# A change to a kernel

A Trainium2 kernel in raw Bass. Each change is traced through the code before it is run; then its result is given, and at the end why.

## The inputs

The reference program's inputs, by name, type and shape:

~~~text
L0_attn_u: float32 [2, 512, 256]
L0_attn_in_proj_kernel: float32 [256, 1288]
L0_attn_conv1d_weight: float32 [768, 4]
L0_attn_conv1d_bias: float32 [768]
L0_attn_dt_bias: float32 [8]
L0_attn_A_log: float32 [8]
L0_attn_D: float32 [8]
L0_attn_norm_weight: float32 [512]
L0_attn_out_proj_kernel: float32 [512, 256]
L0_ffn_in_gamma: float32 [256]
L0_ffn_in_beta: float32 [256]
L0_ffn_agg_w: float32 [256, 256]
L0_ffn_agg_b: float32 [256]
L0_ffn_pn_gamma: float32 [256]
L0_ffn_pn_beta: float32 [256]
L0_ffn_d1_w: float32 [256, 1024]
L0_ffn_d1_b: float32 [1024]
L0_ffn_d2_w: float32 [1024, 256]
L0_ffn_d2_b: float32 [256]
L0_ffn_bc_w: float32 [256, 256]
L0_ffn_bc_b: float32 [256]
L0_ffn_gate_w: float32 [256, 256]
L0_ffn_gate_b: float32 [256]
L0_ffn_out_gamma: float32 [256]
L0_ffn_out_beta: float32 [256]
~~~

## The kernel

This version passes the check below. Parts that the changes do not touch are left out, as marked.

~~~python
from contextlib import ExitStack
import concourse.bass as bass
from concourse import mybir
F32 = mybir.dt.float32
BF16 = mybir.dt.bfloat16
F32R = mybir.dt.float32r
AX = mybir.AxisListType
ALU = mybir.AluOpType
ACT = mybir.ActivationFunctionType
P = 128
def macaron_program(nc: bass.Bass, a, out):
    NB, L, D = a["u"].shape
    KT = D // P
    NT = NB * L // P
    NC = L // P
    DI, CW = a["out_proj"].shape[0], a["conv_w"].shape[1]
    NH = a["D"].shape[0]
# ... lines 18 to 21 left out
    H = a["d1_w"].shape[1]
    HT = H // P
    STEPS = 4
    PAIRS = NT // 2
    LAST = [NC * (b + 1) - 1 for b in range(NB)]
    ORDER = [3, 0, 7, 1, 2, 4, 5, 6]
    EPS_LN, EPS_FFN = 1e-5, 1e-6
    with ExitStack() as ctx:
        def sb(name, shape, dt=F32):
            return ctx.enter_context(nc.sbuf_tensor(name, shape, dt))
        def sem(name):
            return ctx.enter_context(nc.semaphore(name))
# ... lines 34 to 37 left out
        bank = [x[:, :] for x in banks]
        x_sb = [sb(f"x{n}", [P, NT, D]) for n in range(3)]
        x_sb.append(x_sb[0])
        xn = sb("xn", [P, NT, D])
        NI = a["in_proj"].shape[1]
        with ExitStack() as in_proj_only:
            xnT = in_proj_only.enter_context(nc.sbuf_tensor("xnT", [P, 2, KT, NT * P], F32R))
            w_in = in_proj_only.enter_context(nc.sbuf_tensor("w_in", [P, 2, KT, NI], F32R))
# ... lines 46 to 63 left out
        ones_r = sb("ones_r", [P, P], F32R)
        mhalf = sb("mhalf", [P, 1])
        w_out = sb("w_out", [P, XT, D])
        w_gate = sb("w_gate", [P, KT, D])
# ... lines 68 to 72 left out
        gate_b_parts = sb("gate_b_parts", [P, D], F32R)
        gam = sb("gam", [P, D])
        bet = sb("bet", [P, D])
# ... lines 76 to 86 left out
        def col(name):
            g, at, n = row_at[name]
            return cols[g][:, at:at + n]
# ... lines 90 to 100 left out
        LN_TILES = [g[1] for g in LN]
# ... lines 102 to 134 left out
        c1 = sb("c1", [P, HT])
        c1_half = sb("c1_half", [P, HT])
# ... lines 137 to 148 left out
        raw = [flat_xc[:, q * KT * H // 2:(q + 1) * KT * H // 2] for q in range(4)]
        xnT1 = flat_xc[:, 2 * KT * H:2 * KT * H + KT * NT * P].rearrange("p (t n) -> p t n", t=KT)
        AT_IN, AT_MEAN, AT_VAR, AT_DOWN, HW = 0, 8, 24, 32, 8
        def part(q, c):
            w = (w_d1, w_d2)[q // 2][:, c, :, :].rearrange("p t n -> p (t n)")
            n = KT * H // 2
            return w[:, q % 2 * n:(q % 2 + 1) * n]
# ... lines 156 to 176 left out
        raw_in = E_Sd[:, 0:KT * NI].rearrange("p (t n) -> p t n", t=KT)
# ... lines 178 to 181 left out
        after = sb("after", [P, P])
# ... lines 183 to 188 left out
        w_rest = [xt[:, 2 * q:2 * q + 2, :].rearrange("p t n -> p (t n)") for q in range(4)]
# ... lines 190 to 195 left out
        ld_xl, ld_agg, ld_gate, ld_bc, ld_aff, ld_head, ld_in, ld_conv, ld_out = map(
            sem, "ld_xl ld_agg ld_gate ld_bc ld_aff ld_head ld_in ld_conv ld_out".split())
        ld_rows = [sem(f"ld_rows{g}") for g in range(2)]
        ld_x = [sem(f"ld_x{b}") for b in range(NB)]
        ld_d = [sem(n) for n in ("ld_d1_first", "ld_d1_second", "ld_d2_first", "ld_d2_second")]
        consts_zeroed, consts_done, gamma_ready, beta_ready, out_scaled = map(
            sem, "consts_zeroed consts_done gamma_ready beta_ready out_scaled".split())
        rows_T, cols_ready = map(sem, "rows_T cols_ready".split())
        bn_done, ag_done, ve_done, rstd_done, nb_done, nb_in_done, xn_first, xn_mamba, xn2_done, xnn_done = map(
            sem, "bn_done ag_done ve_done rstd_done nb_done nb_in_done xn_first xn_mamba xn2_done xnn_done".split())
        last_ve_done, last_rstd_done = map(sem, "last_ve_done last_rstd_done".split())
# ... lines 207 to 213 stand in the diff
            sem, "last_ps agg_ps c0_done th0_done mean0_ps mu_done".split())
        th_done, sq_done, sq_left, sq_lo, t_left, t_lo, mean_ps, moments_done, m2_done, vs_done, rs_done, gWm_done, hc_done = map(
            sem, "th_done sq_done sq_left sq_lo t_left t_lo mean_ps moments_done m2_done vs_done rs_done gWm_done hc_done".split())
        c1_ps, gW_done, c1_done, h_ps, hs_done, hb_done, gelu_done, h_left, h_lo = map(
            sem, "c1_ps gW_done c1_done h_ps hs_done hb_done gelu_done h_left h_lo".split())
        d2_ps, rep_done, bc_ps, bc_b_done = map(sem, "d2_ps rep_done bc_ps bc_b_done".split())
        ob_done, o_done, og_done, xb_first, xb_done, x_done = map(sem, "ob_done o_done og_done xb_first xb_done x_done".split())
        dt_ps, dt_v, dt_n, dt_e, dt_l, dt_done, ea_done, dA_done, cs_ps, cs_done, rest_done, exps_done, wd_done = map(
            sem, "dt_ps dt_v dt_n dt_e dt_l dt_done ea_done dA_done cs_ps cs_done rest_done exps_done wd_done".split())
        proj_ps, tap0_done, conv_done, xc_done, z_ps, sz_done = map(
            sem, "proj_ps tap0_done conv_done xc_done z_ps sz_done".split())
        ones_r_done, gate_b_done, rows_zeroed = map(sem, "ones_r_done gate_b_done rows_zeroed".split())
        row_of, csT_ps, cs_hi_done, cs_rows_done, mov_done, stat_done = map(
            sem, "row_of csT_ps cs_hi_done cs_rows_done mov_done stat_done".split())
        seg_ready, E_done, M_done, G_ps, Bt_ps, Bt_done = map(
            sem, "seg_ready E_done M_done G_ps Bt_ps Bt_done".split())
# ... lines 230 to 268 left out
        def _(sp):
            def load_rows(g, names):
                for name in names:
                    _, at, n = row_at[name]
# ... lines 273 to 299 left out
        def _(pool):
# ... lines 301 to 312 left out
            def inv_root(dst, src, n):
                return pool.tensor_tensor(dst, src, mhalf[:, 0:1].to_broadcast([P, n]), ALU.pow)
            def ln_rstd(k):
                pool.wait_ge(ve_done, k + 1)
                n = slice(bn_before[k], bn_before[k + 1])
                inv_root(rstd[:, n], ve[:, n], len(LN_TILES[k])).then_inc(rstd_done, 1)
            def thought_rstd(n):
                pool.wait_ge(vs_done, n + 2)
                inv_root(rs[:, :], vs[:, :], NB).then_inc(rs_done, 1)
            def add_beta(x, part):
                pool.wait_ge(beta_ready, 1)
# ... lines 324 to 344 stand in the diff
                pool.tensor_tensor(seg_mov[:, g, :, :], cs_rows[:, g, :].unsqueeze(1).to_broadcast([P, NH, P]),
                                   head_of_row[:, :].unsqueeze(2).to_broadcast([P, NH, P]), ALU.mult).then_inc(mov_done, 1)
            def seg_stationary(g):
# ... lines 348 to 350 left out
                pool.tensor_tensor(seg_stat[:, QT * g:QT * (g + 1), :], cs_hi[:, g, :].bitcast(F32).unsqueeze(1).to_broadcast([P, QT, P]),
                                   tile_of_row[:, :].unsqueeze(2).to_broadcast([P, QT, P]), ALU.mult).then_inc(stat_done, 1)
            def per_head(dst, src, w):
                return pool.tensor_tensor(dst.rearrange("p (h q) -> p h q", h=NH), src.rearrange("p (h q) -> p h q", h=NH),
                                          w.unsqueeze(2).to_broadcast([P, NH, HD]), ALU.mult)
# ... lines 356 to 363 left out
            def scale_w_out():
                pool.wait_ge(ld_out, 16)
                pool.wait_ge(cols_ready, 2)
                for t in range(XT):
                    pool.tensor_scalar(w_out[:, t, :], w_out[:, t, :], col("norm_w")[:, t:t + 1], None, ALU.mult).then_inc(out_scaled, 1)
# ... lines 369 to 380 left out
            def tile_beta(p):
                pool.wait_ge(xn2_done, p + 1)
                add_beta(x_sb[2], slice(ORDER[p], ORDER[p] + 1))
            def add_xn2(p):
# ... lines 385 to 403 stand in the diff
            x_scaled(1)
            seg_stationary(0)
            seg_stationary(1)
# ... lines 407 to 461 left out
        def _(act):
            for name in ("pn_gamma", "pn_beta"):
                _, at, n = row_at[name]
# ... lines 465 to 467 left out
            def turn(r, g):
                n = PAIRS * r + g
                act.wait_ge(xnT_ps, n + 1)
                dst, done = (xnT1, xnT_done) if r == 0 else (xnT[:, 0, :, :], xnT_hi)
                act.activation(dst[:, :, 2 * P * g:2 * P * (g + 1)], bank[n % 2].rearrange("p (t n) -> p t n", t=KT),
                               ACT.Copy).then_inc(done, 1)
            def gate(i):
                act.wait_ge(gate_ps, i + 1)
                act.activation(sg[:, i, :], bank[(2, 3, 6, 7)[i % 4]][:, 0:D], ACT.Tanh, scale=0.5).then_inc(sg_done, 1)
# ... lines 477 to 491 left out
            def in_hi(t):
                act.wait_ge(ld_in, 16)
                act.activation(w_in[:, 0, t, :], raw_in[:, t, :], ACT.Copy).then_inc(w_in_hi, 1)
            def first_pair(g):
                at = bn_before[g]
                act.wait_ge(nb_in_done, g + 1)
                for n, i in enumerate(PAIR[g]):
                    act.activation(xn[:, i, :], x_sb[0][:, i, :], ACT.Identity, bias=nb_in[:, i:i + 1], scale=rstd[:, at + n:at + n + 1])\
                       .then_inc(xn_first, 1)
            def halve_affine():
                act.wait_ge(ld_aff, all_of(2))
                act.activation(gam[:, :], gam[:, :], ACT.Copy, scale=0.5).then_inc(gamma_ready, 1)
                act.activation(bet[:, :], bet[:, :], ACT.Copy, scale=0.5).then_inc(beta_ready, 1)
            act.wait_ge(consts_zeroed, 6)
            act.activation(warm[:, :], mhalf[:, :], ACT.Gelu).then_inc(warm_done, 1)
            act.activation(ones_r[:, :], ones[:, :], ACT.Copy).then_inc(ones_r_done, 1)
# ... lines 508 to 511 left out
            hi(2)
            hi(3)
            mid(2)
# ... lines 515 to 530 stand in the diff
                for n, i in enumerate(PAIR[g]):
                    act.wait_ge(nb_done, g + 1)
                    act.activation(xn[:, i, :], x_sb[1][:, i, :], ACT.Identity, bias=nb[:, i:i + 1], scale=rstd[:, at + n:at + n + 1])\
                       .then_inc(xn_mamba, 1)
            def tap0(n):
# ... lines 536 to 541 left out
                act.activation(cv[:, n % 3, :], bank[(2, 3, 4)[n % 3]], ACT.Identity,
                               bias=col("conv_b")[:, ct:ct + 1], scale=conv_w[:, ct, CW - 1:CW]).then_inc(tap0_done, 1)
# ... lines 544 to 581 left out
            def evac_xnT2(p):
# ... lines 583 to 586 left out
                act.activation(xnT2[:, p % 2, :, :], bank[1][:, 0:D].rearrange("p (t n) -> p t n", t=KT), ACT.Copy)\
                   .then_inc(xnT2_done, 1)
            def gate2(p):
                act.wait_ge(gate2_ps, p + 1)
                act.activation(sg[:, ORDER[p], :], bank[2 + p % 2][:, 0:D], ACT.Tanh, scale=0.5).then_inc(sg2_done, 1)
            def square(p):
                i = ORDER[p]
                act.wait_ge(u_done, p + 1)
                if p >= 1:
# ... lines 596 to 609 stand in the diff
            normalise_pair(1)
            turn(1, 0)
            turn(1, 1)
# ... lines 613 to 617 left out
            turn(1, 2)
# ... lines 619 to 622 left out
            turn(1, 3)
# ... lines 624 to 705 left out
        def _(pe):
# ... lines 707 to 709 left out
            def turn_rows(g):
                pe.wait_ge(ld_rows[g], all_of(len(ROWS[g])))
                pe.transpose(bank[g][:, 0:n_rows[g]], rows[g], ident[0:n_rows[g], 0:n_rows[g]]).then_inc(rows_T, 1)
            def after_last_reader(b, kind, n):
                uses = BANK_USES[b]
                at = uses.index((kind, n))
                if at > 0:
                    last, m = uses[at - 1]
                    pe.wait_ge(*{"turn": (xnT_lo, m + 1), "x": (xt_done, m + 1), "sums": (cs_rows_done, 1), "z": (sz_done, m + 1),
                                 "state": (S_done, m + 1), "G": (M_done, m + 1), "yoff": (yo_done, offs(m) + 1), "y": (yd_done, m + 1),
                                 "u": (uT_done, m + 1), "out": (x2_done, m + 1), "xn": (xnT2_done, m + 1)}[last])
            def turn(r, g):
                n = PAIRS * r + g
                if r == 1:
                    after_last_reader(g % 2, "turn", g)
                if 2 <= n < PAIRS + 2:
                    pe.wait_ge(xnT_done, n - 1)
                if r == 1:
                    pe.wait_ge(xn_mamba, 2 * g + 2)
                else:
                    pe.wait_ge(xn_first, 2 * g + 2)
                for i in PAIR[g]:
                    for t in range(KT):
# ... lines 733 to 740 stand in the diff
                elif i == 2:
# ... lines 742 to 753 stand in the diff
                pe.wait_ge(xl_done, 1)
                for t in range(KT):
                    last = average(AT_MEAN, t, xcol[:, t, :])
                last.then_inc(xl_ps, 1)
                turn_rows(0)
# ... lines 759 to 770 left out
            def thought_agg(f):
# ... lines 772 to 778 left out
                for m in range(KT):
                    at = m * (NB + 1)
                    for t in range(KT):
                        last = pe.matmul(bank[4][:, at:at + width], w_agg[:, t, m * P:(m + 1) * P], xg[:, t, 0:width],
                                         start=(t == 0), stop=(t == KT - 1))
                last.then_inc(agg_ps, 1)
            def first_mean(f):
                pe.wait_ge(th0_done, NB + f)
# ... lines 787 to 799 stand in the diff
                if n == 0:
                    pe.wait_ge(centre_done, 4)
                    pe.wait_ge(rows_zeroed, 3)
# ... lines 803 to 823 stand in the diff
                    for t in range(KT):
                        pe.matmul(both[:, m * 3 * NB:(m + 1) * 3 * NB], centre[:, 0 if t == m else 1, :], T_high[:, t, 0:3, :], start=False, stop=False)
            def down(f, s):
# ... lines 827 to 833 stand in the diff
                            last = pe.matmul(bank[5][:, AT_DOWN + m * 3 * NB:AT_DOWN + (m + 1) * 3 * NB], w_d2[:, c, t, m * P:(m + 1) * P],
                                             H_high[:, t, :, :], start=False, stop=(m == KT - 1 and c == 2 and t == HT - 1))
                last.then_inc(d2_ps, 1)
            def spread_bias(f):
                pe.wait_ge(ld_bc, all_of(2))
# ... lines 839 to 869 stand in the diff
                    dst = bank[5][:, i * 2 * NH:(i + 1) * 2 * NH]
                    for t in range(KT):
                        pe.matmul(dst, xnT[:, 0, t, tok], w_in[:, :, t, base:base + NH], start=(t == 0), stop=False)
                        last = pe.matmul(dst[:, 0:NH], xnT[:, 1, t, tok], w_in[:, 0, t, base:base + NH], start=False, stop=(t == KT - 1))
                    last.then_inc(dt_ps, 1)
            PARTS = ((0, 0), (0, 1), (1, 0))
            def project(n):
                b, ct = divmod(n, CT)
                if n < 2:
                    pe.wait_ge(sg_done, 5 + n)
                elif n == 2:
# ... lines 881 to 887 stand in the diff
                        last = pe.matmul(bank[(2, 3, 4)[n % 3]], w_in[:, w, t, DI + ct * P:DI + (ct + 1) * P], xnT[:, x, t, b * L:(b + 1) * L],
                                         start=(t == 0 and w + x == 0), stop=(t == KT - 1 and w == 1))
                last.then_inc(proj_ps, 1)
            def gate_z(n):
# ... lines 892 to 898 stand in the diff
                    for x, w in PARTS:
                        last = pe.matmul(bank[6 + n % 2], xnT[:, x, t, i * P:(i + 1) * P], w_in[:, w, t, 0:DI],
# ... lines 901 to 989 left out
            def gate2(p):
# ... lines 991 to 995 left out
                dst = bank[2 + p % 2][:, 0:D]
                for t in range(KT):
# ... lines 998 to 1012 stand in the diff
            turn(1, 1)
            dt_products((2 * 0, 2 * 0 + 1))
# ... lines 1015 to 1019 left out
            turn(1, 2)
# ... lines 1021 to 1023 left out
            turn(1, 3)
# ... lines 1025 to 1145 left out
        def _(dve):
            def ln_stats(k, src, wait):
                tiles = LN_TILES[k]
                at = bn_before[k]
                for n, i in enumerate(tiles):
                    wait(i)
                    dve.bn_stats(bn[:, at + n, :], src(n, i)).then_inc(bn_done, 1)
                for n, i in enumerate(tiles):
                    dve.wait_ge(bn_done, at + n + 1)
                    dve.bn_aggr(mv[:, at + n, :], bn[:, at + n, :]).then_inc(ag_done, 1)
                dve.wait_ge(ag_done, bn_before[k + 1])
                dve.tensor_scalar(ve[:, at:bn_before[k + 1]], mv[:, at:bn_before[k + 1], 1], LN_EPS[k], None, ALU.add).then_inc(ve_done, 1)
            def normalise(k, n, src, dst):
                at = bn_before[k] + n
                return dve.tensor_scalar(dst, src, mv[:, at, 0:1], rstd[:, at:at + 1], ALU.subtract, ALU.mult)
            wide = lambda v: v.unsqueeze(2).to_broadcast([P, v.shape[1], NB])
            def without_high(q, at, to):
                dve.wait_ge(w_hi, q + 1)
                if q < KT:
                    dve.scalar_tensor_tensor(out=w_rest[q][:, at:to], in0=raw[q][:, at:to], scalar=col("pn_gamma")[:, q:q + 1],
# ... lines 1166 to 1174 stand in the diff
                dve.wait_ge(cols_ready, g + 1)
            over_t = lambda v: v.unsqueeze(1).to_broadcast([P, KT, NB])
            agg_out = bank[4][:, 0:KT * (NB + 1)].rearrange("p (t c) -> p t c", t=KT)
            def centring():
                dve.wait_ge(consts_done, 3)
                dve.tensor_copy(ident_b[:, :], ident[:, :]).then_inc(centre_done, 1)
                dve.tensor_tensor(centre[:, 0, :], ident[:, :], avg[:, :], ALU.subtract).then_inc(centre_done, 1)
                dve.tensor_scalar(centre[:, 1, :], avg[:, :], -1.0, None, ALU.mult).then_inc(centre_done, 1)
                dve.tensor_copy(centre[:, 2, :], avg[:, :]).then_inc(centre_done, 1)
            def last_columns():
# ... lines 1185 to 1188 left out
                dve.tensor_tensor(xc_col[:, :, :], xcol[:, :, :], over_t(bank[5][:, AT_MEAN:AT_MEAN + NB]), ALU.subtract).then_inc(xl_done, 1)
# ... lines 1190 to 1192 left out
                dve.tensor_tensor(xg[:, :, 0:NB], xc_col[:, :, :], wide(col("in_gamma")), ALU.mult).then_inc(xg_done, 1)
                dve.tensor_copy(xg[:, :, NB:NB + 1], col("in_beta").unsqueeze(2)).then_inc(beta_in_done, 1)
                dve.wait_ge(xl_ps, 3)
                dve.tensor_scalar(vs[:, :], bank[5][:, AT_VAR:AT_VAR + NB], 1.0 + EPS_FFN, EPS_LN * EPS_FFN, ALU.mult, ALU.add).then_inc(vs_done, 1)
            def d2_bias():
                dve.tensor_copy(d2b[:, :, 0, :], wide(col("d2_b"))).then_inc(d2b_done, 1)
                dve.wait_ge(d2b_done, 1)
                dve.tensor_tensor(d2b[:, :, 1, :], d2b[:, :, 0, :], d2b_high[:, :, 0, :], ALU.subtract).then_inc(d2b_done, 1)
                dve.wait_ge(d2b_done, 2)
                dve.tensor_tensor(d2b[:, :, 2, :], d2b[:, :, 1, :], d2b_high[:, :, 1, :], ALU.subtract).then_inc(d2b_done, 1)
            def first_thought():
                dve.wait_ge(agg_ps, 1)
                dve.tensor_tensor(c0[:, :], agg_out[:, :, NB], col("agg_b"), ALU.add).then_inc(c0_done, 1)
                dve.wait_ge(c0_done, 1)
                dve.wait_ge(rs_done, 1)
# ... lines 1208 to 1218 stand in the diff
            def thought_centred(f):
                dve.wait_ge(mean0_ps, f + 1)
                mean = bank[5][:, AT_MEAN:AT_MEAN + NB]
                dve.tensor_tensor(T[:, :, 0, :], th[:, f, :, :], over_t(mean), ALU.subtract).then_inc(th_done, 1)
                dve.tensor_copy(mu[:, 0, :], mean).then_inc(mu_done, 1)
            def thoughts(f, s):
                return (STEPS + 1) * f + s + 1
            def step_parts(f, s):
                n = STEPS * f + s
                now = T[:, :, 0, :]
                dve.wait_ge(th_done, thoughts(f, s))
                dve.tensor_tensor(T[:, :, 1, :], now, T_high[:, :, 0, :], ALU.subtract).then_inc(t_left, 1)
                dve.tensor_tensor(T[:, :, 4, :], now, now, ALU.mult).then_inc(sq_done, 1)
                dve.wait_ge(t_left, n + 1)
                dve.tensor_tensor(T[:, :, 2, :], T[:, :, 1, :], T_high[:, :, 1, :], ALU.subtract).then_inc(t_lo, 1)
# ... lines 1234 to 1237 left out
            def step_mean(f, s):
# ... lines 1239 to 1247 left out
                dve.scalar_tensor_tensor(out=vs[:, :], in0=moments[:, 1, :], scalar=EPS_FFN, in1=m2[:, :], op0=ALU.add,
                                         op1=ALU.subtract).then_inc(vs_done, 1)
            def step_shift(n):
                dve.wait_ge(moments_done, n + 1)
                dve.wait_ge(gW_done, 1)
                dve.tensor_tensor(gWm[:, :, :], gW[:, :].unsqueeze(2).to_broadcast([P, HT, NB]),
                                  moments[:, 0, :].unsqueeze(1).to_broadcast([P, HT, NB]), ALU.mult).then_inc(gWm_done, 1)
            def step_sum(n):
                dve.wait_ge(h_ps, n + 1)
                hidden = bank[4][:, 0:HT * HW].rearrange("p (m r) -> p m r", m=HT)[:, :, 0:3 * NB]
                dve.tensor_reduce(hs[:, :, :], hidden.rearrange("p m (c j) -> p m j c", c=3), AX.X, ALU.add).then_inc(hs_done, 1)
                if n == 0:
                    dve.tensor_copy(gW[:, :], bank[4][:, 0:HT * HW].rearrange("p (m r) -> p m r", m=HT)[:, :, 3 * NB]).then_inc(gW_done, 1)
                    step_shift(0)
            def step_hidden(n):
# ... lines 1263 to 1268 stand in the diff
                for b in range(NB):
                    dve.scalar_tensor_tensor(out=hb[:, :, b], in0=hc[:, :, b], scalar=rs[:, b:b + 1], in1=c1[:, :], op0=ALU.mult,
                                             op1=ALU.add).then_inc(hb_done, 1)
            def step_gelu(n):
                dve.wait_ge(gelu_done, n + 1)
                dve.tensor_tensor(Hh[:, :, 1, :], Hh[:, :, 0, :], H_high[:, :, 0, :], ALU.subtract).then_inc(h_left, 1)
                dve.wait_ge(h_left, n + 1)
                dve.tensor_tensor(Hh[:, :, 2, :], Hh[:, :, 1, :], H_high[:, :, 1, :], ALU.subtract).then_inc(h_lo, 1)
            def step_end(f, s):
                n = STEPS * f + s
# ... lines 1279 to 1281 left out
            def repeat_thought(f):
                dve.wait_ge(th_done, thoughts(f, STEPS))
                dve.wait_ge(mu_done, thoughts(f, STEPS))
                mean = mu[:, STEPS % 2, :]
                for b in range(NB):
                    dve.tensor_scalar(th_rep[:, :, b, :], T[:, :, 0, b].unsqueeze(2).to_broadcast([P, KT, P]), mean[:, b:b + 1], 0.5,
                                      ALU.add, ALU.mult).then_inc(rep_done, 1)
            def gated(i):
                b = i // NC
                dve.scalar_tensor_tensor(out=o[:, i, :], in0=sg[:, i, :], scalar=1.0, in1=bank[4][:, b * D:(b + 1) * D],
                                         op0=ALU.add, op1=ALU.mult).then_inc(ob_done, 1)
            def out_centred(k):
                dve.wait_ge(gamma_ready, 1)
                for n, i in enumerate(LN_TILES[k]):
                    dve.scalar_tensor_tensor(out=o[:, i, :], in0=o[:, i, :], scalar=mv[:, bn_before[k] + n, 0:1], in1=gam[:, :],
                                             op0=ALU.subtract, op1=ALU.mult).then_inc(og_done, 1)
            def out_added(before, k):
# ... lines 1299 to 1305 stand in the diff
            def centred_2(p):
                i, at = ORDER[p], bn_before[OUT2[p // 2]] + p % 2
                dve.scalar_tensor_tensor(out=o[:, i, :], in0=o[:, i, :], scalar=mv[:, at, 0:1], in1=gam[:, :],
                                         op0=ALU.subtract, op1=ALU.mult).then_inc(og_done, 1)
            def added_2(p):
                i, at = ORDER[p], bn_before[OUT2[p // 2]] + p % 2
# ... lines 1312 to 1314 left out
                dve.scalar_tensor_tensor(out=x_sb[3][:, i, :], in0=o[:, i, :], scalar=rstd[:, at:at + 1],
                                         in1=x_sb[2][:, i, :], op0=ALU.mult, op1=ALU.add).then_inc(x_done, 1)
            tiles_of = lambda t: lambda n, i: t[:, i, :]
            x = x_sb[0]
            def first_bn(i):
                dve.wait_ge(ld_x[i // NC], 16)
                dve.bn_stats(bn[:, i, :], x[:, i, :]).then_inc(bn_done, 1)
            def first_ve(g):
                for i in PAIR[g]:
                    dve.wait_ge(bn_done, i + 1)
                    dve.bn_aggr(mv[:, i, :], bn[:, i, :]).then_inc(ag_done, 1)
                dve.wait_ge(ag_done, 2 * g + 2)
                dve.tensor_scalar(ve[:, 2 * g:2 * g + 2], mv[:, 2 * g:2 * g + 2, 1], EPS_LN, None, ALU.add).then_inc(ve_done, 1)
            def first_bias(g):
# ... lines 1329 to 1341 stand in the diff
                dve.wait_ge(rows_zeroed, 1)
                dve.tensor_scalar(gate_b_parts[0:2, :], rows_gate_b, -1.0, None, ALU.mult).then_inc(gate_b_done, 1)
                dve.wait_ge(gate_b_done, 1)
                dve.scalar_tensor_tensor(out=gate_b_parts[0:2, :], in0=gate_b_parts[0:2, :].bitcast(F32), scalar=after[0:2, 0:1],
                                         in1=rows_gate_b, op0=ALU.mult, op1=ALU.add).then_inc(gate_b_done, 1)
            def broadcast_bias():
                dve.wait_ge(ld_bc, all_of(2))
                dve.wait_ge(rows_zeroed, 2)
                dve.tensor_scalar(bc_b_low, rows_bc_b, 0.5, None, ALU.mult).then_inc(bc_b_done, 1)
                dve.tensor_scalar(bc_b_parts[0:2, :], rows_bc_b, -0.5, None, ALU.mult).then_inc(bc_b_done, 1)
                dve.wait_ge(bc_b_done, 2)
                dve.scalar_tensor_tensor(out=bc_b_parts[0:2, :], in0=bc_b_parts[0:2, :].bitcast(F32), scalar=after[0:2, 0:1],
                                         in1=bc_b_low, op0=ALU.mult, op1=ALU.add).then_inc(bc_b_done, 1)
# ... lines 1355 to 1359 left out
            def row_signs():
# ... lines 1361 to 1363 left out
                dve.tensor_tensor(quarter[:, 4:6], quarter[:, 0:2], quarter[:, 2:4], ALU.subtract).then_inc(row_of, 1)
                dve.wait_ge(row_of, 7)
                dve.tensor_tensor(q_hi, quarter[:, 4:5], q_all, ALU.subtract).then_inc(row_of, 1)
            centring()
# ... lines 1368 to 1429 stand in the diff
                dve.wait_ge(bc_ps, 1)
                dve.wait_ge(sg_done, i + 1)
                gated(i)
            def out_stats(g):
                ln_stats(OUT1[g], tiles_of(o), lambda i: dve.wait_ge(o_done, g + 1))
            def mamba_stats(g):
                ln_stats(MAMBA[g], tiles_of(x_sb[1]), lambda i: dve.wait_ge(x_done, i + 1))
            def mamba_bias(g):
                at = bn_before[MAMBA[g]]
                dve.wait_ge(rstd_done, MAMBA[g] + 1)
                dve.scalar_tensor_tensor(out=nb[:, 2 * g:2 * g + 2], in0=mv[:, at:at + 2, 0], scalar=-1.0, in1=rstd[:, at:at + 2],
                                         op0=ALU.mult, op1=ALU.mult).then_inc(nb_done, 1)
            def second_part(g):
                cols_g = slice(2 * P * g, 2 * P * (g + 1))
# ... lines 1444 to 1465 left out
            def convolve(n):
                b, ct = divmod(n, CT)
                dve.wait_ge(tap0_done, n + 1)
                for k in range(1, CW):
                    dst = cv[:, n % 3, k:L]
# ... lines 1471 to 1547 left out
            def last_xn(p):
                i, at = ORDER[p], bn_before[IN2[p]]
# ... lines 1550 to 1588 left out
            def last_scaled():
                dve.wait_ge(last_ps, 1)
                dve.tensor_tensor(xg[:, :, 0:NB], bank[5][:, AT_IN:AT_IN + KT * NB].rearrange("p (t b) -> p t b", t=KT), wide(col("in_gamma")),
                                  ALU.mult).then_inc(xg_done, 1)
# ... lines 1593 to 1606 stand in the diff
            out_centred(OUT1[0])
            out_stats(1)
            out_added(2 * 0, OUT1[0])
# ... lines 1610 to 1618 left out
            gated_1(7)
            out_stats(2)
# ... lines 1621 to 1629 stand in the diff
            out_centred(OUT1[3])
            mamba_bias(2)
            out_added(2 * 3, OUT1[3])
# ... lines 1633 to 1823 left out
~~~

## The check

Each version is built for the chip and then run in the instruction-level simulator with its race detector on. The run must end, and the outputs must be finite and agree with the reference within bounds. A version can fail by a data race, a semaphore race, a deadlock, NaN or inf, wrong values, a read of memory that it has not written, or a refusal by the build. The simulator fills memory that was never written with NaN and refuses most reads of bytes that still belong to an earlier tile.

## Change 1, to the kernel above

~~~diff
--- before.py
+++ after.py
@@ -207,7 +207,7 @@
         xnT_ps, xnT_done, gate_ps, sg_done = map(sem, "xnT_ps xnT_done gate_ps sg_done".split())
         w_in_hi, w_in_lo, xnT_hi, xnT_lo = map(sem, "w_in_hi w_in_lo xnT_hi xnT_lo".split())
         xnT2_ps, xnT2_done, gate2_ps, sg2_done = map(sem, "xnT2_ps xnT2_done gate2_ps sg2_done".split())
-        w_hi, w_left, w_mid, w_lo = map(sem, "w_hi w_left w_mid w_lo".split())
+        w_hi, w_left, w_mid, w_lo, w_lo_pool = map(sem, "w_hi w_left w_mid w_lo w_lo_pool".split())
         centre_done, d2b_done, warm_done = map(sem, "centre_done d2b_done warm_done".split())
         xl_ps, xl_done, beta_in_done, xg_done = map(sem, "xl_ps xl_done beta_in_done xg_done".split())
         last_ps, agg_ps, c0_done, th0_done, mean0_ps, mu_done = map(
@@ -324,21 +324,40 @@
                 pool.tensor_tensor(x[:, part, :], x[:, part, :],
                                    bet[:, :].unsqueeze(1).to_broadcast([P, part.stop - part.start, D]), ALU.add).then_inc(xb_done, 1)
             pool.wait_ge(consts_done, 3)
-            pool.wait_ge(vs_done, 1)
+            def low(q):
+                pool.wait_ge(w_mid, q + 1)
+                pool.wait_ge(w_left, 2 * (q + 1))
+                pool.tensor_tensor(part(q, 2), w_rest[q], part(q, 1), ALU.subtract).then_inc(w_lo_pool, 1)
+            def low_in(t, h):
+                pool.wait_ge(w_in_hi, t + 1)
+                half = slice(h * NI // 2, (h + 1) * NI // 2)
+                pool.tensor_tensor(w_in[:, 1, t, half], raw_in[:, t, half], w_in[:, 0, t, half].bitcast(F32), ALU.subtract).then_inc(w_in_lo, 1)
             pool.wait_ge(vs_done, 1)
             inv_root(rs[:, :], vs[:, :], NB).then_inc(rs_done, 1)
+            low(1)
+            low(2)
             thought_rstd(0)
+            ln_rstd(0)
             thought_rstd(1)
-            ln_rstd(0)
+            low_in(0, 0)
             ln_rstd(1)
+            low_in(0, 1)
             thought_rstd(2)
+            low_in(1, 0)
             ln_rstd(2)
+            low_in(1, 1)
             thought_rstd(3)
             ln_rstd(3)
             def add_xn(g):
                 pair = slice(2 * g, 2 * g + 2)
                 pool.wait_ge(ob_done, 2 * g + 2)
                 pool.tensor_tensor(o[:, pair, :], o[:, pair, :], xn[:, pair, :], ALU.add).then_inc(o_done, 1)
+            def pair_beta(g):
+                pair = slice(2 * g, 2 * g + 2)
+                pool.wait_ge(beta_ready, 1)
+                pool.wait_ge(xn_first, 2 * g + 2)
+                pool.tensor_tensor(x_sb[0][:, pair, :], x_sb[0][:, pair, :], bet[:, :].unsqueeze(1).to_broadcast([P, 2, D]), ALU.add)\
+                    .then_inc(xb_first, 1)
             def seg_moving(g):
                 pool.wait_ge(row_of, 8)
                 pool.wait_ge(cs_rows_done, 5)
@@ -385,19 +404,23 @@
                 i = ORDER[p]
                 pool.wait_ge(ob_done, NT + p + 1)
                 pool.tensor_tensor(o[:, i, :], o[:, i, :], xn[:, i, :], ALU.add).then_inc(o_done, 1)
-            scale_w_out()
+            pair_beta(0)
+            pair_beta(1)
             add_xn(0)
             add_xn(1)
             ln_rstd(OUT1[0])
             ln_rstd(OUT1[1])
+            pair_beta(2)
             ln_rstd(MAMBA[0])
             ln_rstd(MAMBA[1])
             add_xn(2)
             add_xn(3)
+            pair_beta(3)
             ln_rstd(OUT1[2])
             ln_rstd(OUT1[3])
             ln_rstd(MAMBA[2])
             ln_rstd(MAMBA[3])
+            scale_w_out()
             seg_moving(0)
             seg_moving(1)
             x_scaled(0)
@@ -515,16 +538,18 @@
             mid(3)
             gelu(0)
             in_hi(0)
+            in_hi(1)
+            first_pair(0)
             gelu(1)
-            first_pair(0)
-            in_hi(1)
+            turn(0, 0)
+            halve_affine()
             first_pair(1)
             gelu(2)
-            turn(0, 0)
-            halve_affine()
+            turn(0, 1)
             first_pair(2)
             gelu(3)
-            turn(0, 1)
+            gate(0)
+            turn(0, 2)
             def normalise_pair(g):
                 at = bn_before[MAMBA[g]]
                 act.wait_ge(o_done, g + 1)
@@ -596,14 +621,12 @@
                     act.wait_ge(ss_done, p)
                 act.activation(usq, yd[:, p % 2, :], ACT.Square, accum_out=ss[:, i:i + 1]).then_inc(ss_done, 1)
             first_pair(3)
-            turn(0, 2)
-            gate(0)
             gate(1)
+            turn(0, 3)
             gate(2)
             gate(3)
             gate(4)
             gate(5)
-            turn(0, 3)
             gate(6)
             gate(7)
             normalise_pair(0)
@@ -733,8 +756,8 @@
                         last = pe.transpose(bank[n % 2][:, t * 2 * P + (i % 2) * P:t * 2 * P + (i % 2 + 1) * P],
                                             xn[:, i, t * P:(t + 1) * P], ident[:, :])
                 last.then_inc(xnT_ps, 1)
-            def gate(i):
-                if i == 0:
+            def gate(i, parts=(0, 1, 2)):
+                if i == 0 and 0 in parts:
                     pe.wait_ge(ld_gate, all_of(2))
                 if i >= 4:
                     pe.wait_ge(sg_done, i - 3)
@@ -742,12 +765,14 @@
                     pe.wait_ge(c1_done, 2)
                 pe.wait_ge(xnT_done, i // 2 + 1)
                 dst = bank[(2, 3, 6, 7)[i % 4]][:, 0:D]
-                for t in range(KT):
-                    pe.matmul(dst, xnT1[:, t, i * P:(i + 1) * P], w_gate[:, t, :], start=(t == 0), stop=False)
-                if i == 0:
-                    pe.wait_ge(ones_r_done, 1)
-                    pe.wait_ge(gate_b_done, 2)
-                pe.matmul(dst, ones_r[:, :], gate_b_parts[:, :], start=False, stop=True).then_inc(gate_ps, 1)
+                for t in parts:
+                    if t < KT:
+                        pe.matmul(dst, xnT1[:, t, i * P:(i + 1) * P], w_gate[:, t, :], start=(t == 0), stop=False)
+                if KT in parts:
+                    if i == 0:
+                        pe.wait_ge(ones_r_done, 1)
+                        pe.wait_ge(gate_b_done, 2)
+                    pe.matmul(dst, ones_r[:, :], gate_b_parts[:, :], start=False, stop=True).then_inc(gate_ps, 1)
             def average(at, t, moving):
                 return pe.matmul(bank[5][:, at:at + NB], avg[:, :], moving, start=(t == 0), stop=(t == KT - 1))
             def last_in():
@@ -787,13 +812,14 @@
                 for t in range(KT):
                     last = average(AT_MEAN, t, th[:, f, t, :])
                 last.then_inc(mean0_ps, 1)
-            def bias_of_hidden(t):
+            def bias_of_hidden(t, tiles):
                 pe.wait_ge(ld_d[t], 16)
                 pe.wait_ge(cols_ready, 1)
-                for m in range(HT):
-                    last = pe.matmul(bank[6][:, t * HT + m:t * HT + m + 1], raw[t][:, m * P:(m + 1) * P], col("pn_beta")[:, t:t + 1],
+                for m in tiles:
+                    last = pe.matmul(bank[6 + t][:, m:m + 1], raw[t][:, m * P:(m + 1) * P], col("pn_beta")[:, t:t + 1],
                                      start=True, stop=True)
-                last.then_inc(c1_ps, 1)
+                if HT - 1 in tiles:
+                    last.then_inc(c1_ps, 1)
             def means(f, s):
                 n = STEPS * f + s
                 pe.wait_ge(sq_lo, n + 1)
@@ -803,21 +829,27 @@
                 for t in range(KT):
                     last = pe.matmul(bank[5][:, AT_MEAN:AT_MEAN + 7 * NB], centre[:, 2, :], T_high[:, t, :, :], start=(t == 0), stop=(t == KT - 1))
                 last.then_inc(mean_ps, 1)
-            def up(f, s):
+            def up(f, s, tiles=range(HT)):
                 n = STEPS * f + s
-                if n == 0:
-                    pe.wait_ge(w_lo, 2 * KT)
-                    pe.wait_ge(d2b_done, 3)
-                    pe.wait_ge(c0_done, 1)
+                if 0 in tiles:
+                    pe.wait_ge(t_lo, n + 1)
+                    if n == 0:
+                        pe.wait_ge(w_lo, 2)
+                        pe.wait_ge(w_lo_pool, 1)
+                        pe.wait_ge(c0_done, 1)
+                        pe.wait_ge(rows_zeroed, 3)
                 width = 4 if n == 0 else 3
-                for m in range(HT):
+                for m in tiles:
                     for c in range(3):
                         for t in range(KT):
                             last = pe.matmul(bank[4][:, m * HW:m * HW + width * NB], w_d1[:, c, t, m * P:(m + 1) * P], T_high[:, t, 0:width, :],
                                              start=(c == 0 and t == 0), stop=(c == 2 and t == KT - 1))
-                last.then_inc(h_ps, 1)
+                if HT - 1 in tiles:
+                    last.then_inc(h_ps, 1)
             def carried(f, s):
                 pe.wait_ge(moments_done, STEPS * f + s + 1)
+                if f == 0 and s == 0:
+                    pe.wait_ge(d2b_done, 3)
                 both = bank[5][:, AT_DOWN:AT_DOWN + KT * 3 * NB]
                 pe.matmul(both, ident_b[:, :], d2b_high[:, :, :, :], start=True, stop=False)
                 for m in range(KT):
@@ -827,7 +859,8 @@
                 n = STEPS * f + s
                 pe.wait_ge(h_lo, n + 1)
                 if n == 0:
-                    pe.wait_ge(w_lo, 8)
+                    pe.wait_ge(w_lo, 4)
+                    pe.wait_ge(w_lo_pool, 2)
                 for m in range(KT):
                     for c in range(3):
                         for t in range(HT):
@@ -839,31 +872,50 @@
                 pe.wait_ge(bc_b_done, 3)
                 pe.matmul(bank[4], ones_r[:, :], bc_b_parts[:, :].unsqueeze(1).to_broadcast([P, NB, D]), start=True, stop=False)
             def spread(f):
-                pe.wait_ge(rep_done, NB * (f + 1))
                 for b in range(NB):
+                    pe.wait_ge(rep_done, NB * f + b + 1)
                     for t in range(KT):
                         last = pe.matmul(bank[4][:, b * D:(b + 1) * D], th_rep[:, t, b, :], w_bc[:, t, :], start=False,
                                          stop=(b == NB - 1 and t == KT - 1))
                 last.then_inc(bc_ps, 1)
             last_in()
-            bias_of_hidden(0)
+            bias_of_hidden(0, range(0, 2))
+            turn_rows(1)
+            bias_of_hidden(0, range(2, 5))
             thought_agg(0)
-            turn_rows(1)
+            bias_of_hidden(0, range(5, HT))
             first_mean(0)
-            for s in range(STEPS):
-                means(0, s)
-                up(0, s)
-                carried(0, s)
-                if s == 0:
-                    bias_of_hidden(1)
-                if s == 2:
-                    turn(0, 0)
-                if s == 3:
-                    turn(0, 1)
-                down(0, s)
+            bias_of_hidden(1, range(0, 3))
+            up(0, 0, range(0, 2))
+            means(0, 0)
+            up(0, 0, range(2, HT))
+            bias_of_hidden(1, range(3, HT))
+            carried(0, 0)
+            down(0, 0)
+            up(0, 1, range(0, 2))
+            means(0, 1)
+            up(0, 1, range(2, HT))
+            carried(0, 1)
+            turn(0, 0)
+            down(0, 1)
+            gate(0, (0,))
+            up(0, 2, range(0, 2))
+            means(0, 2)
+            up(0, 2, range(2, HT))
+            carried(0, 2)
+            turn(0, 1)
+            down(0, 2)
+            gate(0, (1,))
+            up(0, 3, range(0, 2))
+            means(0, 3)
+            up(0, 3, range(2, HT))
+            carried(0, 3)
+            turn(0, 2)
+            gate(0, (2,))
+            down(0, 3)
             def dt_products(tiles):
                 base = DI + CD
-                pe.wait_ge(w_in_lo, KT)
+                pe.wait_ge(w_in_lo, 2 * KT)
                 for i in tiles:
                     pe.wait_ge(xnT_lo, i // 2 + 1)
                     tok = slice(i * P, (i + 1) * P)
@@ -881,7 +933,7 @@
                     pe.wait_ge(ob_done, NT)
                 else:
                     pe.wait_ge(conv_done, (CW - 1) * (n - 2))
-                pe.wait_ge(w_in_lo, KT)
+                pe.wait_ge(w_in_lo, 2 * KT)
                 pe.wait_ge(xnT_lo, (b + 1) * NC // 2)
                 for t in range(KT):
                     for w, x in PARTS:
@@ -892,7 +944,7 @@
                 after_last_reader(6 + n % 2, "z", n)
                 if n < 2:
                     pe.wait_ge(sg_done, 7 + n)
-                pe.wait_ge(w_in_lo, KT)
+                pe.wait_ge(w_in_lo, 2 * KT)
                 i = Z_ORDER[n]
                 pe.wait_ge(xnT_lo, i // 2 + 1)
                 for t in range(KT):
@@ -998,15 +1050,14 @@
                     pe.matmul(dst, xnT2[:, p % 2, t, :], w_gate[:, t, :], start=(t == 0), stop=False)
                 pe.matmul(dst, ones_r[:, :], gate_b_parts[:, :], start=False, stop=True).then_inc(gate2_ps, 1)
             spread_bias(0)
-            turn(0, 2)
+            gate(1, (0,))
             spread(0)
-            gate(0)
-            gate(1)
+            gate(1, (1, 2))
             gate(2)
             gate(3)
             gate(4)
+            turn(0, 3)
             gate(5)
-            turn(0, 3)
             gate(6)
             gate(7)
             turn(1, 0)
@@ -1166,9 +1217,9 @@
                                              in1=part(q, 0)[:, at:to], op0=ALU.mult, op1=ALU.subtract).then_inc(w_left, (to - at) // 512)
                 else:
                     dve.tensor_tensor(w_rest[q][:, at:to], raw[q][:, at:to], part(q, 0)[:, at:to], ALU.subtract).then_inc(w_left, (to - at) // 512)
-            def low(q, at, to):
+            def low(q):
                 dve.wait_ge(w_mid, q + 1)
-                dve.tensor_tensor(part(q, 2)[:, at:to], w_rest[q][:, at:to], part(q, 1)[:, at:to], ALU.subtract).then_inc(w_lo, (to - at) // 512)
+                dve.tensor_tensor(part(q, 2), w_rest[q], part(q, 1), ALU.subtract).then_inc(w_lo, 2)
             def columns(g):
                 dve.wait_ge(rows_T, g + 1)
                 dve.tensor_copy(cols[g][:, :], bank[g][:, 0:n_rows[g]]).then_inc(cols_ready, 1)
@@ -1208,11 +1259,13 @@
                 for b in range(NB):
                     dve.scalar_tensor_tensor(out=th[:, 0, :, b], in0=agg_out[:, :, b], scalar=rs[:, b:b + 1], in1=c0[:, :], op0=ALU.mult,
                                              op1=ALU.add).then_inc(th0_done, 1)
-            def hidden_bias():
-                dve.wait_ge(c1_ps, 2)
-                dve.tensor_tensor(c1_half[:, :], bank[6][:, 0:HT], col("d1_b"), ALU.add).then_inc(c1_done, 1)
-                dve.wait_ge(c1_done, 1)
-                dve.tensor_tensor(c1[:, :], bank[6][:, HT:2 * HT], c1_half[:, :], ALU.add).then_inc(c1_done, 1)
+            def hidden_bias(t):
+                dve.wait_ge(c1_ps, t + 1)
+                if t == 0:
+                    dve.tensor_tensor(c1_half[:, :], bank[6][:, 0:HT], col("d1_b"), ALU.add).then_inc(c1_done, 1)
+                else:
+                    dve.wait_ge(c1_done, 1)
+                    dve.tensor_tensor(c1[:, :], bank[7][:, 0:HT], c1_half[:, :], ALU.add).then_inc(c1_done, 1)
             def second_thought():
                 dve.wait_ge(agg_ps, 2)
                 dve.tensor_tensor(th[:, 1, :, :], agg_out[:, :, 0:NB], wide(c0[:, :]), ALU.add).then_inc(th0_done, 1)
@@ -1263,6 +1316,8 @@
                 dve.wait_ge(hs_done, n + 1)
                 dve.wait_ge(gWm_done, n + 1)
                 dve.tensor_tensor(hc[:, :, :], hs[:, :, :], gWm[:, :, :], ALU.subtract).then_inc(hc_done, 1)
+                if n == 0:
+                    hidden_bias(1)
                 dve.wait_ge(hc_done, n + 1)
                 dve.wait_ge(rs_done, n + 2)
                 dve.wait_ge(c1_done, 2)
@@ -1299,7 +1354,7 @@
                 dve.wait_ge(rstd_done, k + 1)
                 for n, i in enumerate(LN_TILES[k]):
                     dve.wait_ge(og_done, before + n + 1)
-                    dve.wait_ge(xb_first, i + 1)
+                    dve.wait_ge(xb_first, i // 2 + 1)
                     at = bn_before[k] + n
                     dve.scalar_tensor_tensor(out=x_sb[1][:, i, :], in0=o[:, i, :], scalar=rstd[:, at:at + 1],
                                              in1=x_sb[0][:, i, :], op0=ALU.mult, op1=ALU.add).then_inc(x_done, 1)
@@ -1329,13 +1384,6 @@
                 dve.wait_ge(rstd_done, g + 1)
                 dve.scalar_tensor_tensor(out=nb_in[:, 2 * g:2 * g + 2], in0=mv[:, 2 * g:2 * g + 2, 0], scalar=-1.0, in1=rstd[:, 2 * g:2 * g + 2],
                                          op0=ALU.mult, op1=ALU.mult).then_inc(nb_in_done, 1)
-            def low_in(t):
-                dve.wait_ge(w_in_hi, t + 1)
-                dve.tensor_tensor(w_in[:, 1, t, :], raw_in[:, t, :], w_in[:, 0, t, :].bitcast(F32), ALU.subtract).then_inc(w_in_lo, 1)
-            def tile_beta(i):
-                dve.wait_ge(beta_ready, 1)
-                dve.wait_ge(xn_first, i + 1)
-                dve.tensor_tensor(x[:, i, :], x[:, i, :], bet[:, :], ALU.add).then_inc(xb_first, 1)
             def gate_bias():
                 dve.wait_ge(ld_gate, all_of(2))
                 dve.wait_ge(consts_done, 3)
@@ -1368,62 +1416,58 @@
             last_columns()
             without_high(0, 0, 1024)
             without_high(1, 0, 1024)
-            low(0, 0, 1024)
-            first_thought()
-            low(1, 0, 1024)
             columns(1)
             d2_bias()
+            low(0)
+            first_thought()
+            without_high(2, 0, 1024)
+            hidden_bias(0)
             thought_centred(0)
             step_parts(0, 0)
-            without_high(2, 0, 1024)
+            without_high(3, 0, 1024)
             step_mean(0, 0)
-            without_high(3, 0, 1024)
-            low(2, 0, 1024)
-            low(3, 0, 512)
-            hidden_bias()
+            low(3)
             step_sum(0)
             step_hidden(0)
-            low(3, 512, 1024)
             step_gelu(0)
             first_bn(0)
             first_bn(1)
+            first_ve(0)
             step_end(0, 0)
             step_parts(0, 1)
+            first_bias(0)
             step_mean(0, 1)
-            first_ve(0)
             step_shift(1)
+            first_bn(2)
+            first_bn(3)
             step_sum(1)
             step_hidden(1)
-            first_bias(0)
-            first_bn(2)
             step_gelu(1)
-            first_bn(3)
             first_ve(1)
-            gate_bias()
+            first_bn(4)
+            first_bn(5)
             step_end(0, 1)
             step_parts(0, 2)
             first_bias(1)
             step_mean(0, 2)
-            first_bn(4)
             step_shift(2)
+            gate_bias()
             step_sum(2)
             step_hidden(2)
-            first_bn(5)
             step_gelu(2)
             first_ve(2)
-            broadcast_bias()
+            first_bn(6)
+            first_bn(7)
             step_end(0, 2)
             step_parts(0, 3)
             first_bias(2)
             step_mean(0, 3)
-            first_bn(6)
             step_shift(3)
+            first_ve(3)
             step_sum(3)
             step_hidden(3)
-            first_bn(7)
             step_gelu(3)
-            first_ve(3)
-            tile_beta(0)
+            broadcast_bias()
             first_bias(3)
             step_end(0, 3)
             def gated_1(i):
@@ -1593,14 +1637,8 @@
             repeat_thought(0)
             row_constants()
             row_signs()
-            tile_beta(1)
-            tile_beta(2)
-            low_in(0)
-            tile_beta(3)
             gated_1(0)
-            low_in(1)
             gated_1(1)
-            tile_beta(4)
             gated_1(2)
             gated_1(3)
             out_stats(0)
@@ -1621,9 +1659,6 @@
             out_centred(OUT1[2])
             second_part(0)
             second_part(1)
-            tile_beta(5)
-            tile_beta(6)
-            tile_beta(7)
             out_added(2 * 2, OUT1[2])
             out_stats(3)
             mamba_stats(2)
~~~

### Trace

1. Hunks in order.
- Semaphores: `w_lo_pool` added.
- Pool start: a duplicate `vs_done` wait goes; `low(1)`, `low(2)` and four `low_in` halves are added; `ln_rstd(0)` moves ahead of `thought_rstd(1)`; `pair_beta` is new.
- Pool body: four `pair_beta` calls; `scale_w_out` moves after `ln_rstd(MAMBA[3])`.
- ACT: `in_hi`, `first_pair`, `turn`, `halve_affine` and `gate` are reordered.
- PE: `gate` takes `parts`; `bias_of_hidden` takes `tiles` and writes bank `6 + t`; `up` takes `tiles` and waits `t_lo`, `w_lo`, `w_lo_pool`, `rows_zeroed`; `carried` gets the `d2b_done` wait; `down` waits 4 and 2; `spread` waits per b; the step loop is unrolled; three waits become `w_in_lo, 2 * KT`.
- DVE: whole-part `low`, split `hidden_bias`, `xb_first, i // 2 + 1`; `low_in` and `tile_beta` removed; order changed.

2. Weight remainders. The literal 1024 is one part, KT*H/2, and `ld_d` pairs bias t with part t, so KT=2, H=1024, HT=8. `without_high(q, 0, 1024)` adds 2 to `w_left`, giving 2, 4, 6, 8. Pool `low(1)` waits `w_mid` 2 and `w_left` 4; `low(2)` waits 3 and 6. DVE `low(0)` and `low(3)` bring `w_lo` to 2 and 4; Pool brings `w_lo_pool` to 1 and 2. `up` needs parts 0 and 1: waits 2 and 1. `down` needs parts 2 and 3: waits 4 and 2. Each semaphore has one incrementing engine. All counts match.

3. Can Pool's read of `w_rest` meet a later writer of `xt`? PE waits `w_lo_pool` 1 and 2 before its first `up` and `down`, so everything behind `d2_ps` is ordered after both reads. The operands are all SBUF, which Pool may use.

4. `up` now starts before `means`. Which bytes does it read? `T_high[:, t, 0:width, :]`: rows 0 to 2 are covered by `t_lo, n + 1`. Row 3 is also read at n=0; the old path got it through the `rows_zeroed, 3` wait in `means`, and the new `up` has that wait itself. Rows 4 to 6 are not read by `up`, and `means` keeps its `sq_lo` wait.

5. Does early `up(0, 1)` overwrite bank 4 while `step_sum(0)` reads it? `t_lo` 2 comes from `step_parts(0, 1)`, behind DVE waits on `hs_done`, `gW_done` and the later chain. For the first `up`, `th0_done` 2 in `first_mean` and `c0_done` cover the agg reads. The Trainium skill's PSUM page says `first_mm` clears bits over the whole bank. Each m group closes before the next opens, and a split between m=1 and m=2 leaves none open in bank 4. In the unrolled first-pass steps, bank 5 from `carried` to `down` meets only turns in banks 0 and 1 and gate in bank 2, so its partial sums survive.

6. Bias: t=0 writes bank 6, columns 0 to 7, in tiles 0-1, 2-4, 5-7; t=1 writes bank 7 in tiles 0-2, 3-7. Only the pieces with tile 7 increment `c1_ps`, giving 1 and 2. `hidden_bias(0)` reads bank 6 after 1 and `hidden_bias(1)` reads bank 7 after 2, so DVE on bank 6 does not collide with PE on bank 7. `c1_half` is guarded by `c1_done, 1`. Gate 2 reuses bank 6 after `c1_done, 2`, which covers bank 7 for gate 3 as well.

7. Start of the chains. DVE `columns(1)` waits `rows_T` 2; PE issues `turn_rows(1)` after bias tiles 0-1, which need only `ld_d[0]` and `cols_ready` 1. DVE then runs `low(0)`, `first_thought`, `hidden_bias(0)`; `c1_ps` 1 and `agg_ps` precede `first_mean` on PE. `step_parts(0,0)` frees `up`. `hidden_bias(1)` needs the second piece of bias 1, which PE issues after `up(0,0)`, before `carried`. No cycle. ACT lines 508-511 are left out; the printed calls follow with 2 and 3.

8. Norm chains. Pool order: `thought_rstd(0)`, `ln_rstd(0)`, `thought_rstd(1)`. DVE has `first_ve(0)` before `first_bias(0)`, which precedes `step_mean(0,1)`, so `rstd_done` 1 is available without `vs_done` 3. Next `first_bias(1)` needs `ln_rstd(1)`, behind `low_in(0,0)` and thus `w_in_hi` 1; ACT has `in_hi(0)` and `in_hi(1)` right after `gelu(0)`. `first_bias(2)` needs `ln_rstd(2)`, behind `low_in(1,0)` with `w_in_hi` 2, met. `first_bias(3)` needs `ln_rstd(3)`, behind `vs_done` 5 and `ve_done` 4, both earlier on DVE.

9. PE against ACT. `turn(0,0)` after `carried(0,1)` needs `xn_first` 2; `first_pair(0)` stands before `gelu(1)`. PE `gate(0,(0,))` needs `xnT_done` 1; ACT `turn(0,0)` follows `gelu(1)`. `turn(0,1)` needs `xn_first` 4, given before `gelu(2)`; `turn(0,2)` needs 6, given before `gelu(3)`. `gate(0,(2,))` needs `gate_b_done` 2, from `gate_bias` before `step_sum(2)`. Its three parts run t=0 with start, t=1, then the bias with stop, in bank 2, with no other start there. `gate_ps` rises once per tile.

10. Tail: ACT runs `gate(0)`, `turn(0,2)`, `first_pair(3)`, `gate(1)`, `turn(0,3)`. PE runs gates 1 to 4, `turn(0,3)`, gate 5. Gate 4 needs `sg_done` 1 and `xnT_done` 3; gate 5 needs `sg_done` 2; gate 6 needs 3 and `xnT_done` 4. ACT supplies each before waiting on its dependants. Gate 1 in bank 3 does not disturb bank 4 between `spread_bias` and `spread`. `rep_done` 1 and 2 match one increment per b.

11. Do turns reuse banks 0 and 1 too early? Bank 0: PE waited `cols_ready` 1. Bank 1 was read by `columns(1)`: `up` lost the `d2b_done` wait, but `carried(0,0)` has it, before `turn(0,1)`; `d2_bias` follows `columns(1)` on DVE. The `d2b_high` read itself also follows this wait.

12. `pair_beta(g)` rewrites tiles 2g and 2g+1 of `x_sb[0]` after `xn_first, 2 * g + 2` and `beta_ready`. DVE statistics on them precede `nb_in_done`, so those reads are finished. DVE `out_added` for tiles 0, 3, 7 waits `xb_first` 1, 2, 4. All eight old `tile_beta` calls are gone, so beta is added once. Pool has pairs 0 and 1 before `ln_rstd(OUT1[0])`, pair 2 before `MAMBA[0]`, pair 3 before `OUT1[2]`; each needs only early ACT work. A later alias write to `x_sb[3]` follows on DVE.

13. `low_in` halves cover 0 to NI//2 and NI//2 to NI, four increments against `2 * KT` = 4 in all three printed PE users. `raw_in` shares E_Sd; its later writers are left out, though score work behind the PE projections is ordered by this wait. The output is per partition, so the Q7 ordering warning does not bite.

14. `scale_w_out` now waits behind `ln_rstd(MAMBA[3])`. The printed LN work does not depend on `out_scaled`, whose consumer lines are left out. Remaining DVE moves keep internal waits: `bn_done` for `first_ve`, `moments_done` for `step_shift`, `cols_ready` for `d2_bias`. `broadcast_bias` still follows `gate_bias` with its `consts_done` wait.

15. No fault follows from the printed lines. The riskiest new access is the early `up` reading `T_high` row 3 and writing bank 4, closed by `pe.wait_ge(rows_zeroed, 3)` and `pe.wait_ge(t_lo, n + 1)`. The remaining doubt is hidden users of E_Sd, `xb_first` and `w_in_lo`. The forecast is a pass.

Verdict before the run: it passes the check (chance of passing: 87 in 100).

### Result

The version passed the check. It also gave the right result on a Trainium2 chip.

## Why change 1 passed

A near version failed with a data race:

~~~text
PsumBankConflict: PSUM bank conflict (core 0): PE WRITE(bank6) and the earlier DVE READ(bank6) both use PSUM bank 6, partitions 0-31, and nothing orders them: the earlier instruction is DVE instruction #23 and engine PE is only synchronized with DVE instructions through #21.
Prior Instruction I-2478 : DVE TensorTensor wait:S[c1_ps]>=1 out=[dt.float32@c1_half_set:[[8, 128], [1, 8]]] in=[dt.float32@bank6_set:[[512, 128], [1, 8]], dt.float32@cols1_set+2:[[20, 128], [1, 8]]] op=AluOpType.add  update:S[c1_done]++1
[cut]
~~~

From that version to this one:

~~~diff
--- before.py
+++ after.py
@@ -817,5 +817,5 @@
                 pe.wait_ge(cols_ready, 1)
                 for m in tiles:
-                    last = pe.matmul(bank[6][:, t * HT + m:t * HT + m + 1], raw[t][:, m * P:(m + 1) * P], col("pn_beta")[:, t:t + 1],
+                    last = pe.matmul(bank[6 + t][:, m:m + 1], raw[t][:, m * P:(m + 1) * P], col("pn_beta")[:, t:t + 1],
                                      start=True, stop=True)
                 if HT - 1 in tiles:
@@ -1266,5 +1266,5 @@
                 else:
                     dve.wait_ge(c1_done, 1)
-                    dve.tensor_tensor(c1[:, :], bank[6][:, HT:2 * HT], c1_half[:, :], ALU.add).then_inc(c1_done, 1)
+                    dve.tensor_tensor(c1[:, :], bank[7][:, 0:HT], c1_half[:, :], ALU.add).then_inc(c1_done, 1)
             def second_thought():
                 dve.wait_ge(agg_ps, 2)
~~~

The change lets PE compute the second half of the hidden bias while DVE may still be reading the first. On PE, `bias_of_hidden(1, range(0, 3))` follows `first_mean(0)`, whose `th0_done` wait reaches only `first_thought()`. On DVE, `hidden_bias(0)` comes later, after `without_high(2, 0, 1024)`. Nothing makes PE wait for `c1_done` there.

What keeps this right is the destination `bank[6 + t][:, m:m + 1]`. The t=0 results go to bank 6 and the t=1 results to bank 7. DVE reads bank 7 only after `dve.wait_ge(c1_ps, t + 1)` has seen 2. PE reuses both banks in gates 2 and 3, behind `pe.wait_ge(c1_done, 2)`.

The near version put t=1 at columns 8 to 15 of bank 6. Its message names DVE's `c1_half` add, #23, reading columns 0 to 7 of bank 6, while PE is synchronized only through #21. It prints no PE instruction line; the writer is likely the first t=1 bias piece.

Disjoint columns do not help. The rule is in the message and in the Trainium skill's PSUM page: TensorE and VectorE must not touch one bank and quadrant at once. In the kernel before the change, DVE read the bias sums in bank 6 in `hidden_bias()`, after `dve.wait_ge(c1_ps, 2)`, when both halves were finished.

The trace in hindsight. The forecast was right. Step 6 decided it: it separated DVE's bank 6 read from PE's bank 7 writes and found the `c1_done` guard before the gates. It closed the collision by the banks, without spelling out that no wait orders the two instructions. Steps 13 and 14 rested partly on left-out lines: the other users of `E_Sd` and the consumers of `out_scaled`. Step 7 assumed that the ACT lines before `hi(2)` handle parts 0 and 1. The pass settles those doubts for the race detector and for deadlock in this program. The separate chip run gave the right result, but it does not prove order on every schedule.

To carry over. When a change splits a PSUM result so that VectorE reads one half while TensorE may write the other, check for a wait between them or for separate banks; disjoint columns in the same bank and quadrant are not enough.
